# A change to a kernel

A Trainium2 kernel in Tile for eight cores. Each change is traced through the code before it is run; then its result is given, and at the end why.

## The inputs

From the reference program:

~~~python
kernel_name = 'mk_adaln_d1_jaxref_r8_5d3679'
~~~

The reference program's inputs, by name, type and shape, before any split over the cores:

~~~text
L0_attn_x: bfloat16 [4, 1024, 256]
L0_attn_ln1_w: bfloat16 [256]
L0_attn_in_proj_w: bfloat16 [4256, 256]
L0_attn_conv_w: bfloat16 [2176, 1, 4]
L0_attn_conv_b: bfloat16 [2176]
L0_attn_A_log: bfloat16 [32]
L0_attn_D_param: bfloat16 [32]
L0_attn_dt_bias: bfloat16 [32]
L0_attn_mnorm_w: bfloat16 [2048]
L0_attn_out_proj_w: bfloat16 [256, 2048]
L0_attn_ln2_w: bfloat16 [256]
L0_attn_mlp_in_w: bfloat16 [2048, 256]
L0_attn_mlp_out_w: bfloat16 [256, 1024]
L0_ffn_weight: bfloat16 [256, 256]
L0_ffn_rram_variation: bfloat16 [256, 256]
L0_c: bfloat16 [4, 256]
L0_wmod: bfloat16 [256, 1536]
~~~

## The kernel

This version passes the check below.

~~~python
import functools
from concourse import mybir
import concourse.bass as bass
from concourse.libnrt import (
    PhysicalAddress,
    get_dma_mask_from_physical,
    logical_to_physical_core_id,
    TRN2_NUM_CORES_PER_NODE,
)
from concourse.kernels.custom_comms.operand import DstId, remote_transfer
BF = mybir.dt.bfloat16
F32 = mybir.dt.float32
F16 = mybir.dt.float16
ALU = mybir.AluOpType
AF = mybir.ActivationFunctionType
AX = mybir.AxisListType
def input_shard_spec():
    ab = ("core_a", "core_b")
    return {
        "L0_attn_x": (ab, None, None),
        "L0_c": (ab, None),
        "L0_attn_A_log": ("hbm",),
        "L0_attn_D_param": ("hbm",),
        "L0_attn_dt_bias": ("hbm",),
        "L0_attn_mnorm_w": ("hbm",),
        "L0_attn_out_proj_w": (None, "hbm"),
    }
@functools.cache
def _phys(slot):
    return [
        logical_to_physical_core_id(lg, slot, trn_type="TRN2")
        for lg in range(TRN2_NUM_CORES_PER_NODE)
    ]
def _route(arm, rank_to):
    ph = _phys(arm.node_id_4 & 1)
    lg = ph.index(arm.pa.phys)
    dst = ph[lg - lg % 8 + rank_to]
    pa = PhysicalAddress.from_phys(dst)
    return DstId(rid=pa.rid, pnc=pa.pnc), get_dma_mask_from_physical(arm.pa.phys, dst)
def _mask_to(arm, rank_from, rank_to):
    ph = _phys(arm.node_id_4 & 1)
    lg = ph.index(arm.pa.phys)
    base = lg - lg % 8
    return get_dma_mask_from_physical(ph[base + rank_from], ph[base + rank_to])
def _rank(arm):
    ph = _phys(arm.node_id_4 & 1)
    return ph.index(arm.pa.phys) % 8
def kernel(tc, ins, outs):
    nc = tc.nc
    V, S, G, T = nc.vector, nc.scalar, nc.gpsimd, nc.tensor
    i_ = {k.replace("L0_attn_", "").replace("L0_ffn_", "").replace("L0_", ""): v for k, v in ins.items()}
    pid = nc.sync.partition_id()
    q = pid % 2
    from contextlib import ExitStack
    ENG = mybir.EngineType
    es = ExitStack()
    with es:
        es.enter_context(tc.manual_schedule(engines={ENG.PE, ENG.Activation, ENG.DVE, ENG.Pool, ENG.SP}))
        P = es.enter_context(tc.sbuf_pool(name="const", bufs=1))
        W1 = es.enter_context(tc.sbuf_pool(name="w1", bufs=1))
        W2 = es.enter_context(tc.sbuf_pool(name="w2", bufs=2))
        W4 = es.enter_context(tc.sbuf_pool(name="w4", bufs=7))
        XSP = es.enter_context(tc.sbuf_pool(name="xs", bufs=1))
        PG = es.enter_context(tc.psum_pool(name="pg", bufs=2))
        PX = es.enter_context(tc.psum_pool(name="px", bufs=3))
        PY = es.enter_context(tc.psum_pool(name="py", bufs=2))
        PD = es.enter_context(tc.psum_pool(name="pd", bufs=1))
        def pg(name="pg", dt=F32, n=512):
            return PG.tile([128, n], dt, name=name, tag="pg")
        BLK = [(0, 512), (512, 256), (768, 256)]
        NB = len(BLK)
        x = i_["x"]
        xT = XSP.tile([128, 2, 1024], BF, name="xT", tag="XS2")
        ipw = i_["in_proj_w"]
        wx = P.tile([128, 2, 1024], BF, name="wx")
        wz = P.tile([128, 2, 1024], BF, name="wz")
        wbc = P.tile([128, 2, 128], BF, name="wbc")
        wdt = P.tile([128, 2, 16], BF, name="wdt")
        wmod = XSP.tile([128, 2, 1536], BF, name="wmod", tag="XS3")
        wmv = i_["wmod"][:, :].rearrange("(k p) n -> p k n", p=128)
        hv = P.tile([16, 2], BF, name="hv")
        cw = P.tile([128, 9, 4], BF, name="cw")
        cb = P.tile([128, 9], BF, name="cb")
        cwd, cbd = i_["conv_w"], i_["conv_b"]
        wo = P.tile([128, 8, 256], BF, name="wo")
        wmi = P.tile([128, 2, 2048], BF, name="wmi")
        wmo = P.tile([128, 8, 256], BF, name="wmo")
        wf = W1.tile([128, 2, 256], BF, name="wf")
        wr = W1.tile([128, 2, 256], BF, name="wr")
        xown = [P.tile([128, 2, n // 2], BF, name="xown%d" % i) for i, (_, n) in enumerate(BLK)]
        hown = [P.tile([128, 2, n // 2], BF, name="hown%d" % i) for i, (_, n) in enumerate(BLK)]
        def vecload(name, src, cols, eng):
            t = P.tile([128, cols], BF, name=name)
            eng.dma_start(out=t[:], in_=src.rearrange("(k p) -> p k", p=128))
            return t
        nc.sync.dma_start_transpose(out=xT[:, :, 0:512], in_=x[0, 0:512, :])
        c_sb = vecload("c_sb", i_["c"][0, :], 2, nc.scalar)
        nc.scalar.dma_start(out=wmod[:, :, 0:512], in_=wmv[:, :, 0:512])
        nc.sync.dma_start_transpose(out=xT[:, :, 512:1024], in_=x[0, 512:1024, :])
        ln1 = vecload("ln1", i_["ln1_w"][:], 2, nc.scalar)
        nc.sync.dma_start_transpose(out=wbc[:], in_=ipw[4096:4224, :])
        nc.sync.dma_start_transpose(out=wdt[:], in_=ipw[bass.ds(q * 16 + 4224, 16), :])
        nc.scalar.dma_start(out=cw[:, 8, :], in_=cwd[2048:2176, :, :].rearrange("p o t -> p (o t)"))
        nc.scalar.dma_start(out=cb[:, 8:9], in_=cbd[2048:2176].unsqueeze(1))
        nc.sync.dma_start_transpose(out=wx[:], in_=ipw[bass.ds(q * 1024 + 2048, 1024), :])
        nc.sync.dma_start(out=hv[:, 0:1], in_=i_["A_log"][:].unsqueeze(1))
        nc.sync.dma_start(out=hv[:, 1:2], in_=i_["dt_bias"][:].unsqueeze(1))
        nc.sync.dma_start(
            out=cw[:, 0:8, :],
            in_=cwd[bass.ds(q * 1024, 1024), :, :].rearrange("(k p) o t -> p k (o t)", p=128),
        )
        nc.sync.dma_start(
            out=cb[:, 0:8], in_=cbd[bass.ds(q * 1024, 1024)].rearrange("(k p) -> p k", p=128)
        )
        nc.sync.dma_start_transpose(out=wz[:], in_=ipw[bass.ds(q * 1024, 1024), :])
        for i, (t0, n) in enumerate(BLK):
            nc.sync.dma_start(out=xown[i][:], in_=xT[:, :, bass.ds(q * (n // 2) + t0, n // 2)])
        S.preload_act_table_set("natural_log_exp_and_others")
        onesm = P.tile([128, 128], BF, name="onesm")
        V.memset(onesm[:], 1.0 / 256.0)
        epsc = P.tile([128, 2], F32, name="epsc")
        V.memset(epsc[:, 0:1], 1e-5)
        V.memset(epsc[:, 1:2], 1e-19)
        ident = P.tile([128, 128], BF, name="ident")
        V.memset(ident[:], 1.0)
        G.affine_select(
            out=ident[:], in_=ident[:], pattern=[[1, 128]], compare_op=ALU.is_equal,
            fill=0.0, base=0, channel_multiplier=-1,
        )
        cenm = P.tile([128, 2, 128], BF, name="cenm")
        V.memset(cenm[:, 0, :], -1.0 / 256.0)
        V.tensor_tensor(out=cenm[:, 1, :], in0=ident[:], in1=onesm[:], op=ALU.subtract)
        ones1 = P.tile([128, 128], BF, name="ones1")
        V.memset(ones1[:], 1.0)
        caus = P.tile([128, 64], F32, name="caus")
        G.memset(caus[:], 1.0)
        for hf in range(2):
            G.affine_select(
                out=caus[64 * hf : 64 * hf + 64, :], in_=caus[64 * hf : 64 * hf + 64, :],
                pattern=[[1, 64]], compare_op=ALU.is_ge, fill=0.0, base=0, channel_multiplier=-1,
            )
        rmask = P.tile([128, 8, 64], BF, name="rmask")
        G.memset(rmask[:], 1.0)
        G.memset(rmask[:, :, 0:1], 0.0)
        KL8 = P.tile([128, 8, 192], F16, name="KL8")
        MV8 = P.tile([128, 16, 8, 64], F16, name="MV8")
        dgz = nc.dram_tensor("dgz", [2, 16, 16, 16, 64], F16)
        KL = [KL8[:, 4 * g : 4 * g + 4, :] for g in range(2)]
        mk = P.tile([128, 64], F16, name="mk")
        mt = P.tile([128, 64], F16, name="mt")
        G.memset(mk[96:128, :], -20000.0)
        G.affine_select(out=mk[96:128, :], in_=mk[96:128, :], pattern=[[1, 64]], compare_op=ALU.is_ge,
                        fill=0.0, base=-2, channel_multiplier=-2)
        G.memset(mt[96:128, :], 1.0)
        G.affine_select(out=mt[96:128, :], in_=mt[96:128, :], pattern=[[1, 64]], compare_op=ALU.is_ge,
                        fill=0.0, base=0, channel_multiplier=-2)
        G.affine_select(out=mt[96:128, :], in_=mt[96:128, :], pattern=[[-1, 64]], compare_op=ALU.is_ge,
                        fill=0.0, base=1, channel_multiplier=2)
        G.memset(MV8[64:96, :, :, :].rearrange("p a b c -> p (a b c)").bitcast(F32), 0.0)
        for g in range(2):
            nc.sync.dma_start(
                out=dgz[:, :, :, 8 * g : 8 * g + 8, :].rearrange("r q h c t -> (r q) h c t"), in_=MV8[64:96, :, :, :]
            )
        for g in range(2):
            G.memset(KL[g].rearrange("p a b -> p (a b)").bitcast(F32), 0.0)
            G.memset(KL[g][64:96, :, :], 1.0)
            G.tensor_copy(out=KL[g][96:128, :, 64:128], in_=mk[96:128, :].unsqueeze(1).to_broadcast([32, 4, 64]))
        mhi = P.tile([128, 1], F32, name="mhi")
        mlo = P.tile([128, 1], F32, name="mlo")
        selr = P.tile([128, 16], F16, name="selr")
        idv = ident[:].rearrange("p (g e h) -> p g e h", e=2, h=16)
        V.tensor_reduce(out=mhi[:], in_=idv[:, :, 0, :], axis=AX.XY, op=ALU.add)
        V.tensor_reduce(out=mlo[:], in_=idv[:, :, 1, :], axis=AX.XY, op=ALU.add)
        V.tensor_reduce(
            out=selr[:], in_=ident[:].rearrange("p (g h) -> p h g", h=16), axis=AX.X, op=ALU.max
        )
        G.tensor_copy(out=MV8[0:64, :, 0, :], in_=selr[0:64, :].unsqueeze(2).to_broadcast([64, 16, 64]))
        G.tensor_copy(out=MV8[96:128, :, 0, :], in_=mt[96:128, :].unsqueeze(1).to_broadcast([32, 16, 64]))
        for r0, r1 in ((0, 64), (96, 128)):
            v = MV8[r0:r1, :, :, :].rearrange("p a b c -> p (a b c)").bitcast(F32).rearrange("p (a b c) -> p a b c", a=16, b=8)
            for c in range(1, 8):
                G.tensor_copy(out=v[:, :, c, :], in_=v[:, :, 0, :])
        xn = P.tile([128, 2, 1024], BF, name="xn")
        xTs = P.tile([128, 2, 4, 8, 2, 64], BF, name="xTs")
        BT = P.tile([128, 1024], BF, name="BT")
        GC = P.tile([128, 2, 1024], BF, name="GC")
        sz = P.tile([128, 8, 1024], BF, name="sz")
        mod = P.tile([128, 12], F32, name="mod")
        ca1 = P.tile([128, 2], F32, name="ca1")
        sc = P.tile([128, 2], BF, name="sc")
        cf = P.tile([128, 2], F32, name="cf")
        def modcols(j0, j1):
            mp = pg("mp")
            for j in range(j0, j1):
                for kt in range(2):
                    T.matmul(
                        mp[:, j : j + 1], lhsT=wmod[:, kt, 128 * j : 128 * j + 128],
                        rhs=sc[:, kt : kt + 1], start=(kt == 0), stop=(kt == 1),
                    )
            V.tensor_copy(out=mod[:, j0:j1], in_=mp[:, j0:j1])
        def f32vec(name, src, cols):
            t = P.tile([128, cols], F32, name=name)
            V.tensor_copy(out=t[:], in_=src)
            return t
        def rsqrt(out, src, scale):
            lv = W1.tile([128, src.shape[-1]], F32, name="lv", tag="lv")
            S.activation(out=lv[:], in_=src, func=AF.Ln, bias=epsc[:, 0:1], scale=scale)
            S.activation(out=out, in_=lv[:], func=AF.Exp, scale=-0.5)
        nrm = [{}, {}]
        def n1(b):
            d = nrm[b]
            tk = slice(512 * b, 512 * b + 512)
            mean = pg("mean")
            for kt in range(2):
                T.matmul(mean[:], lhsT=onesm[:], rhs=xT[:, kt, tk], start=(kt == 0), stop=(kt == 1))
            d["xc"] = xc = W2.tile([128, 2, 512], BF, name="xc", tag="dty")
            d["sq"] = sq = W1.tile([128, 2, 512], BF, name="sq", tag="s%d" % b)
            for kt in range(2):
                V.tensor_tensor(out=xc[:, kt, :], in0=xT[:, kt, tk], in1=mean[:], op=ALU.subtract)
                S.activation(out=sq[:, kt, :], in_=xc[:, kt, :], func=AF.Square)
        def n2(b):
            d = nrm[b]
            xc, sq = d["xc"], d["sq"]
            var = pg("var")
            for kt in range(2):
                T.matmul(var[:], lhsT=onesm[:], rhs=sq[:, kt, :], start=(kt == 0), stop=(kt == 1))
            rs = W2.tile([128, 512], BF, name="rs")
            rsqrt(rs[:], var[:], 1.0)
            V.tensor_tensor(out=xc[:], in0=xc[:], in1=rs[:].unsqueeze(1).to_broadcast([128, 2, 512]), op=ALU.mult)
        def n3(b):
            d = nrm[b]
            xc = d["xc"]
            d["sq2"] = sq2 = W1.tile([128, 2, 512], BF, name="sq2", tag="s%d" % (2 + b))
            d["hT"] = hT = W1.tile([128, 2, 512], BF, name="hT", tag="s%d" % (4 + b))
            for kt in range(2):
                V.tensor_scalar(
                    out=hT[:, kt, :], in0=xc[:, kt, :], scalar1=ca1[:, kt : kt + 1],
                    scalar2=mod[:, kt : kt + 1], op0=ALU.mult, op1=ALU.add,
                )
                S.activation(out=sq2[:, kt, :], in_=hT[:, kt, :], func=AF.Square)
        def n4(b):
            d = nrm[b]
            hT, sq2 = d["hT"], d["sq2"]
            tk = slice(512 * b, 512 * b + 512)
            var2 = pg("var2")
            for kt in range(2):
                T.matmul(var2[:], lhsT=onesm[:], rhs=sq2[:, kt, :], start=(kt == 0), stop=(kt == 1))
            rs2 = W2.tile([128, 512], BF, name="rs2", tag="rs")
            rsqrt(rs2[:], var2[:], 1.0)
            V.tensor_tensor(
                out=xn[:, :, tk], in0=hT[:], in1=rs2[:].unsqueeze(1).to_broadcast([128, 2, 512]), op=ALU.mult
            )
            for i, (t0, n) in enumerate(BLK):
                if t0 // 512 == b:
                    nc.sync.dma_start(out=hown[i][:], in_=hT[:, :, bass.ds(q * (n // 2) + t0 % 512, n // 2)])
        V.tensor_scalar(out=cf[:], in0=c_sb[:], scalar1=-1.0, scalar2=80.0, op0=ALU.mult, op1=ALU.min)
        S.activation(out=cf[:], in_=cf[:], func=AF.Exp)
        n1(0)
        n1(1)
        V.tensor_scalar(out=cf[:], in0=cf[:], scalar1=1.0, scalar2=None, op0=ALU.add)
        V.reciprocal(out=cf[:], in_=cf[:])
        V.tensor_tensor(out=sc[:], in0=cf[:], in1=c_sb[:], op=ALU.mult)
        modcols(0, 4)
        V.tensor_scalar(out=ca1[:], in0=mod[:, 2:4], scalar1=1.0, scalar2=None, op0=ALU.add)
        n2(0)
        n3(0)
        ln1f = f32vec("ln1f", ln1[:], 2)
        for w in (wbc, wdt):
            for kt in range(2):
                V.tensor_scalar(out=w[:, kt, :], in0=w[:, kt, :], scalar1=ln1f[:, kt : kt + 1], scalar2=None, op0=ALU.mult)
        wdt8 = P.tile([128, 2, 8, 16], BF, name="wdt8")
        V.tensor_copy(out=wdt8[:], in_=wdt[:].unsqueeze(2).to_broadcast([128, 2, 8, 16]))
        wB2 = P.tile([128, 2, 2, 64], BF, name="wB2")
        wC2 = P.tile([128, 2, 2, 64], BF, name="wC2")
        V.tensor_copy(out=wB2[:], in_=wbc[:, :, 0:64].unsqueeze(2).to_broadcast([128, 2, 2, 64]))
        V.tensor_copy(out=wC2[:], in_=wbc[:, :, 64:128].unsqueeze(2).to_broadcast([128, 2, 2, 64]))
        halo = P.tile([128, 10, 3], BF, name="halo")
        dW = P.tile([128, 10, 4, 128], BF, name="dW", tag="big")
        dup = P.tile([128, 2, 2, 64], BF, name="dup")
        sel16 = P.tile([16, 8, 16], BF, name="sel16")
        cvec = P.tile([128, 5], BF, name="cvec")
        bcf = P.tile([128, 12], F32, name="bcf")
        Alog, dtb = bcf[:, 10:11], bcf[:, 11:12]
        V.tensor_copy(out=dup[:, 0, :, :], in_=ident[:, 0:64].unsqueeze(1).to_broadcast([128, 2, 64]))
        V.tensor_copy(out=dup[:, 1, :, :], in_=ident[:, 64:128].unsqueeze(1).to_broadcast([128, 2, 64]))
        V.tensor_copy(out=sel16[:], in_=ident[0:16, 0:16].unsqueeze(1).to_broadcast([16, 8, 16]))
        V.tensor_copy(out=cvec[:, 0:4], in_=cw[:, 8, :])
        V.tensor_copy(out=cvec[:, 4:5], in_=cb[:, 8:9])
        vp = pg("vp")
        for i in range(2):
            T.matmul(vp[:, 5 * i : 5 * i + 5], lhsT=dup[:, i, :, :].rearrange("p a b -> p (a b)"), rhs=cvec[:], start=True, stop=True)
        T.matmul(vp[:, 10:12], lhsT=sel16[:].rearrange("p a b -> p (a b)"), rhs=hv[:], start=True, stop=True)
        V.tensor_copy(out=bcf[:], in_=vp[:, 0:12])
        cwf = f32vec("cwf", cw[:].rearrange("p a b -> p (a b)"), 36)
        cbf = f32vec("cbf", cb[:, 0:8], 8)
        def conv_w(k, t):
            return bcf[:, 5 * (k - 8) + t : 5 * (k - 8) + t + 1] if k >= 8 else cwf[:, 4 * k + t : 4 * k + t + 1]
        def conv_b(k):
            return bcf[:, 5 * (k - 8) + 4 : 5 * (k - 8) + 5] if k >= 8 else cbf[:, k : k + 1]
        def diag(k, eng=None):
            for t in range(4):
                (eng or V).tensor_scalar(out=dW[:, k, t, :], in0=ident[:], scalar1=conv_w(k, t), scalar2=None, op0=ALU.mult)
        diag(8)
        n4(0)
        n2(1)
        diag(9)
        n3(1)
        n4(1)
        Dv = P.tile([128, 8], BF, name="Dv")
        for e in range(2):
            nc.sync.dma_start(
                out=Dv[64 * e : 64 * e + 64, :],
                in_=i_["D_param"][:].rearrange("(k e) -> e k", e=2)[e : e + 1, :].to_broadcast([64, 8]),
            )
        nc.sync.dma_start(out=wmod[:, :, 512:1536], in_=wmv[:, :, 512:1536])
        mnw = vecload("mnw", i_["mnorm_w"][:], 8, nc.sync)
        ln2 = vecload("ln2", i_["ln2_w"][:], 2, nc.sync)
        nc.sync.dma_start_transpose(out=wo[:], in_=i_["out_proj_w"][:, :])
        nc.sync.dma_start_transpose(out=wmi[:], in_=i_["mlp_in_w"][:, :])
        nc.sync.dma_start_transpose(out=wmo[:], in_=i_["mlp_out_w"][:, :])
        nc.sync.dma_start_transpose(out=wf[:], in_=i_["weight"][:, :])
        nc.sync.dma_start_transpose(out=wr[:], in_=i_["rram_variation"][:, :])
        negA = P.tile([128, 1], F32, name="negA")
        cvn = [0]
        def cvt():
            cvn[0] += 1
            k = cvn[0] % 6
            if k < 3:
                return PX.tile([128, 512], F32, name="cv", tag="dps")
            if k < 5:
                return PY.tile([128, 512], F32, name="cv", tag="yp")
            return PD.tile([128, 512], F32, name="cv", tag="sp")
        def proj(lhs, tk, name):
            p = cvt() if name == "pZ" else pg(name)
            for kt in range(2):
                T.matmul(p[:], lhsT=lhs(kt), rhs=xn[:, kt, tk], start=(kt == 0), stop=(kt == 1))
            return p
        def pre(k, b):
            tk = slice(512 * b, 512 * b + 512)
            if k < 8:
                p = proj(lambda kt: wx[:, kt, 128 * k : 128 * k + 128], tk, "pX")
            else:
                w = wB2 if k == 8 else wC2
                p = proj(lambda kt: w[:, kt, :, :].rearrange("p a b -> p (a b)"), tk, "pB")
            U = W4.tile([128, 515], BF, name="U", tag="U")
            if b == 0:
                V.memset(U[:, 0:3], 0.0)
            else:
                V.tensor_copy(out=U[:, 0:3], in_=halo[:, k, :])
            V.tensor_copy(out=U[:, 3:515], in_=p[:])
            if b == 0:
                V.tensor_copy(out=halo[:, k, :], in_=U[:, 512:515])
            return U
        def conv(k, b, U):
            p = cvt()
            for t in range(4):
                T.matmul(p[:], lhsT=dW[:, k, t, :], rhs=U[:, t : t + 512], start=(t == 0), stop=(t == 3))
            tk = slice(512 * b, 512 * b + 512)
            if k < 8:
                S.activation(
                    out=xTs[:, b, k % 4, :, k // 4, :], in_=p[:].rearrange("p (c s) -> p c s", s=64),
                    func=AF.Silu, bias=conv_b(k),
                )
            elif k == 8:
                S.activation(out=BT[:, tk], in_=p[:], func=AF.Silu, bias=conv_b(8))
            else:
                S.activation(out=GC[64:128, 0, tk], in_=p[64:128, :], func=AF.Silu, bias=conv_b(9)[64:128, :])
                S.activation(out=GC[0:64, 1, tk], in_=p[0:64, :], func=AF.Silu, bias=conv_b(9)[0:64, :])
        def zpart(b, k):
            tk = slice(512 * b, 512 * b + 512)
            p = proj(lambda kt: wz[:, kt, 128 * k : 128 * k + 128], tk, "pZ")
            S.activation(out=sz[:, k, tk], in_=p[:], func=AF.Silu)
        XS = [None, None]
        def xtrans(b):
            XS[b] = [
                XSP.tile([128, 4, 8, 128], BF, name="XS%d" % (2 * b + a), tag="XS%d" % (2 * b + a)) for a in range(2)
            ]
            for a in range(2):
                nc.sync.dma_start_transpose(
                    out=XS[b][a][:].rearrange("p k c f -> p (k c) f"),
                    in_=xTs[:, b, :, :, :, :].rearrange("p k c a s -> p (k c a s)"),
                )
        dts = [{}, {}]
        def dt1(b):
            d = dts[b]
            tk = slice(512 * b, 512 * b + 512)
            dp = pg("dp")
            for kt in range(2):
                T.matmul(dp[:], lhsT=wdt8[:, kt, :, :].rearrange("p a b -> p (a b)"), rhs=xn[:, kt, tk], start=(kt == 0), stop=(kt == 1))
            d["y"] = y = W2.tile([128, 512], F32, name="dty", tag="dty")
            ay = W1.tile([128, 512], F32, name="day", tag="s%d" % b)
            S.activation(out=y[:], in_=dp[:], func=AF.Relu, bias=dtb)
            S.activation(out=ay[:], in_=dp[:], func=AF.Abs, bias=dtb)
            S.activation(out=ay[:], in_=ay[:], func=AF.Exp, scale=-1.0)
            S.activation(out=ay[:], in_=ay[:], func=AF.Ln, bias=1.0)
            G.tensor_tensor(out=y[:], in0=y[:], in1=ay[:], op=ALU.add)
            d["da"] = da = W1.tile([128, 512], F32, name="dda", tag="s%d" % (4 + b))
            G.tensor_scalar(out=da[:], in0=y[:], scalar1=negA[:], scalar2=-80.0, op0=ALU.mult, op1=ALU.max)
        def dt2(b):
            d = dts[b]
            y = d["y"]
            S.activation(out=y[32:64, :], in_=y[32:64, :], func=AF.Ln, bias=epsc[32:64, 1:2])
        def dt3(b):
            d = dts[b]
            y, da = d["y"], d["da"]
            cum = W1.tile([128, 512], F32, name="cum", tag="s%d" % (2 + b))
            V.tensor_tensor_scan(cum[:], rmask[:].rearrange("p a b -> p (a b)"), da[:], 0.0, op0=ALU.mult, op1=ALU.add)
            G.tensor_scalar(out=y[0:32, :], in0=cum[0:32, :], scalar1=-1.0, scalar2=None, op0=ALU.mult)
            G.tensor_copy(out=y[64:96, :], in_=cum[64:96, :])
            hi = W4.tile([128, 515], F16, name="hi", tag="U")
            G.tensor_copy(out=hi[0:96, 0:512], in_=y[0:96, :])
            G.tensor_tensor(out=y[0:96, :], in0=y[0:96, :], in1=hi[0:96, 0:512], op=ALU.subtract)
            G.tensor_scalar(out=y[0:96, :], in0=y[0:96, :], scalar1=mlo[0:96, :], scalar2=None, op0=ALU.mult)
            vt = P.tile([128, 512], F16, name="val%d" % b)
            d["v"] = vt
            d["hi"] = hi
            del hi
        def dt4(b):
            d = dts[b]
            vt, hi, y = d["v"], d["hi"], d["y"]
            V.scalar_tensor_tensor(out=vt[0:96, :], in0=hi[0:96, 0:512], scalar=mhi[0:96, :], in1=y[0:96, :], op0=ALU.mult, op1=ALU.add)
        def fill(g, n=1):
            vt = dts[g // 2]["v"]
            g2 = 4 * (g % 2)
            sl = slice(64 * g2, 64 * g2 + 256 * n)
            G.tensor_copy(out=KL8[0:64, g2 : g2 + 4 * n, 64:128], in_=vt[0:64, sl].rearrange("p (c s) -> p c s", s=64))
            for r in range(2):
                nc.sync.dma_start(
                    out=dgz[r, :, :, 4 * g : 4 * g + 4 * n, :].rearrange("q h c t -> (q h) c t")[0:256:17, :, :],
                    in_=vt[64 + 16 * r : 80 + 16 * r, sl].rearrange("p (c s) -> p c s", s=64),
                )
            nc.sync.dma_start(
                out=MV8[64:96, :, g2 : g2 + 4 * n, :],
                in_=dgz[:, :, :, 4 * g : 4 * g + 4 * n, :].rearrange("r q h c t -> (r q) h c t"),
            )
        Btok = P.tile([128, 16, 64], BF, name="Btok")
        def gpart(b):
            gps = pg("gps")
            bps = PG.tile([128, 8, 64], BF, name="bps", tag="pg")
            for c8 in range(8):
                c = 8 * b + c8
                ck = slice(64 * c, 64 * c + 64)
                for hf in range(2):
                    T.matmul(
                        gps[64 * hf : 64 * hf + 64, 64 * c8 : 64 * c8 + 64], lhsT=BT[0:64, ck], rhs=GC[0:64, 1, ck],
                        start=True, stop=True, skip_group_check=True,
                    )
            for c8 in range(8):
                c = 8 * b + c8
                ck = slice(64 * c, 64 * c + 64)
                for hf in range(2):
                    T.transpose(bps[64 * hf : 64 * hf + 64, c8, :], BT[0:64, ck], ident[0:64, 0:64])
            V.tensor_copy(out=Btok[:, 8 * b : 8 * b + 8, :], in_=bps[:])
            tk = slice(512 * b, 512 * b + 512)
            for hf in range(2):
                rows = slice(64 * hf, 64 * hf + 64)
                V.tensor_tensor(
                    out=GC[rows, hf, tk].rearrange("p (c s) -> p c s", s=64),
                    in0=gps[rows, :].rearrange("p (c s) -> p c s", s=64),
                    in1=caus[rows, :].unsqueeze(1).to_broadcast([64, 8, 64]), op=ALU.mult,
                )
        Dvf = P.tile([128, 8], F32, name="Dvf")
        dD = P.tile([128, 8, 128], BF, name="dD")
        ln2f = P.tile([128, 2], F32, name="ln2f")
        mnf = P.tile([128, 8], F32, name="mnf")
        cb1 = P.tile([128, 2], F32, name="cb1")
        ga = P.tile([128, 2], F32, name="ga")
        gt = P.tile([128, 2], F32, name="gt")
        scb = P.tile([128, 2, 128], BF, name="scb")
        gbr = P.tile([128, 256], F32, name="gbr")
        wfin = P.tile([128, 2, 256], BF, name="wfin")
        def guard(out, src, tmp):
            V.tensor_scalar(out=tmp, in0=src, scalar1=0.0, scalar2=2.0, op0=ALU.is_ge, op1=ALU.mult)
            V.scalar_tensor_tensor(out=out, in0=src, scalar=-1.0, in1=src, op0=ALU.mult, op1=ALU.max)
            V.tensor_scalar(out=out, in0=out, scalar1=0.25, scalar2=None, op0=ALU.max)
            V.scalar_tensor_tensor(out=out, in0=tmp, scalar=-1.0, in1=out, op0=ALU.add, op1=ALU.mult)
        def late(i):
            if i == 0:
                V.tensor_copy(out=Dvf[:], in_=Dv[:])
                V.tensor_copy(out=ln2f[:], in_=ln2[:])
                V.tensor_copy(out=mnf[:], in_=mnw[:])
                for k in range(4):
                    V.tensor_scalar(out=dD[:, k, :], in0=ident[:], scalar1=Dvf[:, k : k + 1], scalar2=None, op0=ALU.mult)
            elif i == 1:
                for k in range(4, 8):
                    V.tensor_scalar(out=dD[:, k, :], in0=ident[:], scalar1=Dvf[:, k : k + 1], scalar2=None, op0=ALU.mult)
            elif i == 3:
                modcols(4, 12)
                V.tensor_scalar(out=cb1[:], in0=mod[:, 8:10], scalar1=1.0, scalar2=None, op0=ALU.add)
                guard(ga[:], mod[:, 4:6], gt[:])
                V.tensor_copy(out=scb[:], in_=sc[:].unsqueeze(2).to_broadcast([128, 2, 128]))
            elif i == 4:
                gp = pg("gp")
                for kt in range(2):
                    T.matmul(gp[:, 0:256], lhsT=scb[:, kt, :], rhs=wmod[:, kt, 1280:1536], start=(kt == 0), stop=(kt == 1))
                gbt = W1.tile([128, 256], F32, name="gbt", tag="s0")
                gbs = W1.tile([128, 256], F32, name="gbs", tag="s1")
                V.tensor_copy(out=gbs[:], in_=gp[:, 0:256])
                guard(gbr[:], gbs[:], gbt[:])
            elif i == 5:
                for k in range(4):
                    V.tensor_scalar(out=wo[:, k, :], in0=wo[:, k, :], scalar1=mnf[:, k : k + 1], scalar2=None, op0=ALU.mult)
            elif i == 6:
                for k in range(4, 8):
                    V.tensor_scalar(out=wo[:, k, :], in0=wo[:, k, :], scalar1=mnf[:, k : k + 1], scalar2=None, op0=ALU.mult)
            elif i == 7:
                V.tensor_scalar(out=wmi[:, 0, :], in0=wmi[:, 0, :], scalar1=ln2f[:, 0:1], scalar2=None, op0=ALU.mult)
            elif i == 8:
                V.tensor_scalar(out=wmi[:, 1, :], in0=wmi[:, 1, :], scalar1=ln2f[:, 1:2], scalar2=None, op0=ALU.mult)
        def late_ffn():
            wq = W1.tile([128, 2, 256], F32, name="wq", tag="s4")
            wq2 = W1.tile([128, 2, 256], F32, name="wq2", tag="s5")
            G.tensor_scalar(out=wq[:], in0=wf[:], scalar1=0.2, scalar2=0.6, op0=ALU.is_gt, op1=ALU.mult)
            G.tensor_scalar(out=wq2[:], in0=wf[:], scalar1=-0.2, scalar2=-0.6, op0=ALU.is_lt, op1=ALU.mult)
            G.tensor_tensor(out=wq[:], in0=wq[:], in1=wq2[:], op=ALU.add)
            G.tensor_tensor(out=wq[:], in0=wq[:], in1=wr[:], op=ALU.add)
            return wq
        S.activation(out=negA[:], in_=Alog, func=AF.Exp)
        G.tensor_scalar(out=negA[:], in0=negA[:], scalar1=-1.0, scalar2=None, op0=ALU.mult)
        dt1(0)
        dt1(1)
        dt2(0)
        dt2(1)
        S.preload_act_table_set("silu_and_others")
        order = [8, 9, 0, 4, 1, 5, 2, 6, 3, 7]
        prev = None
        for kt in range(2):
            V.tensor_scalar(out=wx[:, kt, :], in0=wx[:, kt, :], scalar1=ln1f[:, kt : kt + 1], scalar2=None, op0=ALU.mult)
        for i, k in enumerate(order):
            cur = (k, 0, pre(k, 0))
            if i + 2 < len(order):
                diag(order[i + 2])
            if prev:
                conv(*prev)
            prev = cur
            if i == 4:
                dt3(0)
            if i == 6:
                dt3(1)
            if i == 9:
                dt4(0)
                fill(0, 2)
        conv(*prev)
        xtrans(0)
        for kt in range(2):
            V.tensor_scalar(out=wz[:, kt, :], in0=wz[:, kt, :], scalar1=ln1f[:, kt : kt + 1], scalar2=None, op0=ALU.mult)
        prev = None
        for i, k in enumerate(order):
            cur = (k, 1, pre(k, 1))
            if prev:
                conv(*prev)
            prev = cur
            if i == 2:
                dt4(1)
                wq = late_ffn()
            late(i)
        conv(*prev)
        xtrans(1)
        gpart(0)
        for k in range(8):
            zpart(0, k)
        V.scalar_tensor_tensor(
            out=wfin[:], in0=wq[:], scalar=0.5, in1=gbr[:].unsqueeze(1).to_broadcast([128, 2, 256]),
            op0=ALU.mult, op1=ALU.mult,
        )
        gpart(1)
        for k in range(8):
            zpart(1, k)
        hFs = [P.tile([128, 512], F32, name="hF%d" % i) for i in range(2)]
        hG = P.tile([128, 512], F32, name="hG")
        front = {}
        AX_AT = {0: (3,), 1: (4,), 2: (5,), 3: (6,), 4: (7, 8), 5: (9,), 6: (10,), 7: (11,), 8: (12, 13), 9: (14, 15)}
        HGV = (8, 9, 10)
        def f_decay(c):
            kl = KL[c // 4 % 2]
            E = W1.tile([128, 2, 512], BF, name="E", tag="s%d" % (c % 3))
            for a in range(2):
                dps = PX.tile([128, 512], F32, name="dps", tag="dps")
                lh = kl[:, c % 4, 64:192] if a == 0 else kl[:, c % 4, 0:128]
                T.matmul(
                    dps[:], lhsT=lh, rhs=MV8[:, 8 * a : 8 * a + 8, c % 8, :],
                    start=True, stop=True,
                )
                S.activation(out=E[:, a, :], in_=dps[:], func=AF.Exp)
            front[c] = {"E": E}
        aSs = P.tile([128, 16, 8], F32, name="aSs")
        dNs = P.tile([128, 16, 8], F32, name="dNs")
        aXs = {}
        def f_small(g, n=1):
            p = PX.tile([128, 2, 4 * n, 8], F32, name="small", tag="dps")
            for a in range(2):
                for c in range(4 * n):
                    cc = 4 * (g % 2) + c
                    lh = KL8[:, cc, 64:192] if a == 0 else KL8[:, cc, 0:128]
                    T.matmul(p[:, a, c, :], lhsT=lh, rhs=MV8[:, 8 * a : 8 * a + 8, cc, 63], start=True, stop=True)
            for a in range(2):
                for t, so in ((aSs, 64 * a), (dNs, 64 - 64 * a)):
                    S.activation(out=t[so : so + 64, 4 * g : 4 * g + 4 * n, :], in_=p[so : so + 64, a, :, :], func=AF.Exp)
        def f_mask(c):
            d = front[c]
            ck = slice(64 * c, 64 * c + 64)
            d["M"] = M = W1.tile([128, 2, 8, 64], BF, name="M", tag="s%d" % (3 + c % 2))
            V.tensor_tensor(
                out=M[:], in0=d["E"][:].rearrange("p a (j t) -> p a j t", t=64),
                in1=GC[:, :, ck].unsqueeze(2).to_broadcast([128, 2, 8, 64]), op=ALU.mult,
            )
        def f_scale(c):
            if c < 15:
                b, c8 = divmod(c, 8)
                aXs[c] = W4.tile([128, 515], BF, name="aX", tag="U")
                aX = aXs[c][:, 0:512].rearrange("p (a b) -> p a b", b=64)
                G.tensor_tensor(
                    out=aX.rearrange("p (k e) f -> p k e f", e=2),
                    in0=XS[b][0][:, :, c8, :].rearrange("p k (e f) -> p k e f", e=2),
                    in1=aSs[:, c, :].rearrange("p (k e) -> p k e", e=2).unsqueeze(3).to_broadcast([128, 4, 2, 64]), op=ALU.mult,
                )
        def chunk_back(c):
            b, c8 = divmod(c, 8)
            d = front.pop(c)
            M, dN = d["M"], dNs[:, c, :]
            ck = slice(64 * c, 64 * c + 64)
            if c < 15:
                aXt = aXs.pop(c)
                aX = aXt[:, 0:512].rearrange("p (a b) -> p a b", b=64)
                sp = PD.tile([128, 512], F32, name="sp", tag="sp")
                T.matmul(sp[64:128, :], lhsT=Btok[0:64, c, :], rhs=aX[0:64, :, :].rearrange("p a b -> p (a b)"), start=True, stop=True)
                T.matmul(sp[0:64, :], lhsT=Btok[64:128, c, :], rhs=aX[64:128, :, :].rearrange("p a b -> p (a b)"), start=True, stop=True)
                hF = hFs[c % 2]
                if c > 0:
                    (V if c in HGV else G).tensor_tensor(
                        out=hG[:].rearrange("p (j f) -> p j f", f=64), in0=hFs[1 - c % 2][:].rearrange("p (j f) -> p j f", f=64),
                        in1=dN.unsqueeze(2).to_broadcast([128, 8, 64]), op=ALU.mult,
                    )
                for ca in AX_AT.get(c, ()):
                    f_scale(ca)
                if c > 0:
                    V.tensor_tensor(out=hF[:], in0=hG[:], in1=sp[:], op=ALU.add)
                else:
                    V.tensor_copy(out=hF[:], in_=sp[:])
                nb, n8 = divmod(c + 1, 8)
                hv4 = hF[:].rearrange("p (k f) -> p k f", f=128)
                S.activation(out=XS[nb][0][64:128, :, n8, :], in_=hv4[64:128], func=AF.Copy)
                S.activation(out=XS[nb][1][0:64, :, n8, :], in_=hv4[0:64], func=AF.Copy)
            yp = PY.tile([128, 8, 64], F32, name="yp", tag="yp")
            for k in range(8):
                T.matmul(yp[:, k, :], lhsT=dD[:, k, :], rhs=xTs[:, b, k % 4, c8, k // 4, :], start=(k == 0), stop=False, skip_group_check=True)
            for k in range(8):
                a, jj = divmod(k, 4)
                for e in range(2):
                    j = 2 * jj + e
                    T.matmul(
                        yp[64 * e : 64 * e + 64, k, :], lhsT=XS[b][a][:, jj, c8, 64 * e : 64 * e + 64], rhs=M[:, a, j, :],
                        start=False, stop=True, skip_group_check=True,
                    )
            d["yp"] = yp
            return yp
        gd = P.tile([64, 1024], BF, name="gd")
        def chunk_out(c, yp):
            b, c8 = divmod(c, 8)
            ck = slice(64 * c, 64 * c + 64)
            V.tensor_tensor(out=sz[:, :, ck], in0=yp[:], in1=sz[:, :, ck], op=ALU.mult)
        def chunk_sq(c):
            ck = slice(64 * c, 64 * c + 64)
            p = pg("gram")
            for k in range(8):
                T.matmul(p[0:64, 0:64], lhsT=sz[:, k, ck], rhs=sz[:, k, ck], start=(k == 0), stop=(k == 7))
            V.tensor_tensor(out=gd[:, ck], in0=p[0:64, 0:64], in1=ident[0:64, 0:64], op=ALU.mult)
        st = [P.tile([128, 2, 3, n // 2], BF, name="st%d" % i) for i, (_, n) in enumerate(BLK)]
        rv = [P.tile([128, 3, n // 2], BF, name="rv%d" % i) for i, (_, n) in enumerate(BLK)]
        own = [P.tile([128, 3, n // 2], BF, name="own%d" % i) for i, (_, n) in enumerate(BLK)]
        fin = [P.tile([128, n // 256, 256], BF, name="fin%d" % i) for i, (_, n) in enumerate(BLK)]
        gat = [nc.dram_tensor("gat%d" % i, [8, n // 256, 128, 256], BF) for i, (_, n) in enumerate(BLK)]
        pos = {}
        def out_o(i, o, h=None):
            t0, n = BLK[i]
            if h != 1:
                pos[i, o] = pg("po")
            p = pos[i, o]
            for k in range(8) if h is None else range(4 * h, 4 * h + 4):
                T.matmul(p[:, 0:n], lhsT=wo[:, k, 128 * o : 128 * o + 128], rhs=sz[:, k, t0 : t0 + n], start=(k == 0), stop=(k == 7))
            if h != 0:
                S.activation(out=st[i][:, :, o, :], in_=p[:, 0:n].rearrange("p (u t) -> p u t", u=2), func=AF.Copy)
        def out_ss(i):
            t0, n = BLK[i]
            p = pg("pss")
            T.matmul(p[:, 0:n], lhsT=ones1[0:64, :], rhs=gd[:, t0 : t0 + n], start=True, stop=True)
            V.tensor_copy(out=st[i][:, :, 2, :], in_=p[:, 0:n].rearrange("p (u t) -> p u t", u=2))
        def exchange(i):
            sem = coll.sems[i]
            for arm in tc.SwitchCoreId([ENG.Pool], n=512):
                r = _rank(arm)
                dst, mask = _route(arm, r ^ 1)
                coll.remote_dma_fused(
                    [remote_transfer(dst_ids=[dst], dma_engine_mask=mask, remote_sem=sem.sem,
                                     src=st[i][:, 1 - r % 2, :, :], dst=rv[i][:])]
                )
                coll.wait_inc(sem, bin(_mask_to(arm, r ^ 1, r)).count("1"), acquire=[rv[i][:]])
            nc.sync.dma_start(out=own[i][:], in_=st[i][:, bass.ds(q, 1), :, :].squeeze(1))
        def mm2(p, lhs, rhs, n):
            for kt in range(n):
                T.matmul(p, lhsT=lhs(kt), rhs=rhs(kt), start=(kt == 0), stop=(kt == n - 1))
        def alloc(i):
            flats = [
                XSP.tile([128, 4096], BF, name="pb%d_%d" % (i, t), tag="XS%d" % t) for t in ((0, 1), (2,), (3,))[i]
            ]
            known = {}
            pos = [0]
            def get(name, dt, *shape):
                if name not in known:
                    n = 1
                    for k in shape:
                        n *= k
                    n *= 2 if dt == F32 else 1
                    if pos[0] % 4096 + n > 4096:
                        pos[0] += 4096 - pos[0] % 4096
                    known[name] = flats[pos[0] // 4096][:, pos[0] % 4096 : pos[0] % 4096 + n]
                    pos[0] += n
                v = known[name]
                v = v.bitcast(F32) if dt == F32 else v
                return v.rearrange("p (a b) -> p a b", a=shape[0]) if len(shape) == 2 else v
            return get
        def post(i):
            m = BLK[i][1] // 2
            al = alloc(i)
            tot = al("tot", BF, 3, m)
            V.tensor_tensor(out=tot[:], in0=own[i][:], in1=rv[i][:], op=ALU.add)
            rsm = al("rsm", BF, m)
            rsqrt(rsm[:], tot[:, 2, :], 1.0 / 2048.0)
            yield
            xr = al("xr", BF, 2, m)
            V.tensor_tensor(out=xr[:], in0=tot[:, 0:2, :], in1=rsm[:].unsqueeze(1).to_broadcast([128, 2, m]), op=ALU.mult)
            V.tensor_tensor(out=xr[:], in0=xr[:], in1=hown[i][:], op=ALU.add)
            sq = al("sqp", BF, 2, m)
            S.activation(out=sq[:], in_=xr[:], func=AF.Square)
            yield
            p = pg("pv")
            mm2(p[:, 0:m], lambda k: onesm[:], lambda k: sq[:, k, :], 2)
            rsx = al("rsx", BF, m)
            rsqrt(rsx[:], p[:, 0:m], 1.0)
            xn2 = al("xn2", BF, 2, m)
            V.tensor_tensor(out=xn2[:], in0=xr[:], in1=rsx[:].unsqueeze(1).to_broadcast([128, 2, m]), op=ALU.mult)
            yield
            hg = al("hg", BF, 8, m)
            w = 512 // m
            gt_ = {}
            def gmm(k0):
                if i == 1:
                    p1 = PX.tile([128, 512], F32, name="pgate", tag="dps")
                    p2 = PX.tile([128, 512], F32, name="pup", tag="dps") if k0 == 0 else PD.tile([128, 512], F32, name="pup", tag="sp")
                elif i == 2 and k0 == 0:
                    p1 = PY.tile([128, 512], F32, name="pgate", tag="yp")
                    p2 = PY.tile([128, 512], F32, name="pup", tag="yp")
                else:
                    p1 = pg("pgate")
                    p2 = PX.tile([128, 512], F32, name="pup", tag="dps") if i == 0 else pg("pup")
                for k in range(k0, k0 + w):
                    sl = slice(m * (k - k0), m * (k - k0) + m)
                    mm2(p1[:, sl], lambda kt: wmi[:, kt, 128 * k : 128 * k + 128], lambda kt: xn2[:, kt, :], 2)
                for k in range(k0, k0 + w):
                    sl = slice(m * (k - k0), m * (k - k0) + m)
                    mm2(p2[:, sl], lambda kt: wmi[:, kt, 1024 + 128 * k : 1024 + 128 * k + 128], lambda kt: xn2[:, kt, :], 2)
                gt_[k0] = (p1, p2)
            def gact(k0):
                p1, p2 = gt_.pop(k0)
                sg = W2.tile([128, 512], BF, name="sg", tag="sg")
                S.activation(out=sg[:], in_=p1[:], func=AF.Silu)
                V.tensor_tensor(out=hg[:, k0 : k0 + w, :].rearrange("p a b -> p (a b)"), in0=p2[:], in1=sg[:], op=ALU.mult)
            xg = al("xg", BF, 2, m)
            for o in range(2):
                V.scalar_tensor_tensor(
                    out=xg[:, o, :], in0=xr[:, o, :], scalar=ga[:, o : o + 1], in1=xown[i][:, o, :],
                    op0=ALU.mult, op1=ALU.add,
                )
            if i == 1:
                gmm(0)
                gmm(4)
                yield
                gact(0)
                gact(4)
                yield
            else:
                for k0 in range(0, 8, w):
                    gmm(k0)
                    gact(k0)
                    if w == 4 or k0 % 4 == 2:
                        yield
            x1 = al("x1", BF, 2, m)
            p = pg("pmo")
            for o in range(2):
                mm2(p[:, m * o : m * o + m], lambda k: wmo[:, k, 128 * o : 128 * o + 128], lambda k: hg[:, k, :], 8)
            for o in range(2):
                V.scalar_tensor_tensor(
                    out=x1[:, o, :], in0=p[:, m * o : m * o + m], scalar=ga[:, o : o + 1], in1=xg[:, o, :],
                    op0=ALU.mult, op1=ALU.add,
                )
            yield
            pc = PY.tile([128, 2, m], F32, name="pc", tag="yp")
            for o in range(2):
                for kt in range(2):
                    T.matmul(pc[:, o, :], lhsT=cenm[:, int(o == kt), :], rhs=x1[:, kt, :], start=(kt == 0), stop=(kt == 1))
            sq = al("sqp", BF, 2, m)
            S.activation(out=sq[:], in_=pc[:], func=AF.Square)
            yield
            p = pg("pvar")
            mm2(p[:, 0:m], lambda k: onesm[:], lambda k: sq[:, k, :], 2)
            rsl = al("rsm", BF, m)
            rsqrt(rsl[:], p[:, 0:m], 1.0)
            h2 = al("h2", BF, 2, m)
            V.tensor_tensor(out=h2[:], in0=pc[:], in1=rsl[:].unsqueeze(1).to_broadcast([128, 2, m]), op=ALU.mult)
            yield
            for kt in range(2):
                V.tensor_scalar(
                    out=h2[:, kt, :], in0=h2[:, kt, :], scalar1=cb1[:, kt : kt + 1],
                    scalar2=mod[:, 6 + kt : 7 + kt], op0=ALU.mult, op1=ALU.add,
                )
            lt = al("lt", BF, 2, m)
            V.tensor_scalar(out=lt[:], in0=h2[:], scalar1=-0.33, scalar2=None, op0=ALU.is_lt)
            V.scalar_tensor_tensor(out=lt[:], in0=h2[:], scalar=0.33, in1=lt[:], op0=ALU.is_gt, op1=ALU.subtract)
            yield
            p = pg("pf")
            nt = m // 128
            for tt in range(nt):
                o = p[:, 256 * tt : 256 * tt + 256]
                for kt in range(2):
                    T.matmul(o[:, 128 * kt : 128 * kt + 128], lhsT=x1[:, kt, 128 * tt : 128 * tt + 128], rhs=ident[:], start=(tt == 0 and kt == 0), stop=False, skip_group_check=True)
                for kt in range(2):
                    T.matmul(o, lhsT=lt[:, kt, 128 * tt : 128 * tt + 128], rhs=wfin[:, kt, :], start=False, stop=(kt == 1), skip_group_check=True)
            V.tensor_copy(out=fin[i][:], in_=p[:, 0 : 256 * nt].rearrange("p (a b) -> p a b", a=nt))
        def gather(i):
            t0, n = BLK[i]
            nt = n // 256
            sem = coll.sems[NB + i]
            od = outs[0]
            nc.scalar.dma_start(out=gat[i][0, :, :, :].rearrange("t p d -> p t d"), in_=fin[i][:])
            for arm in tc.SwitchCoreId([ENG.Pool, ENG.SP], n=512):
                r = _rank(arm)
                if r:
                    dst, mask = _route(arm, 0)
                    for tt in range(nt):
                        coll.remote_dma_fused(
                            [remote_transfer(dst_ids=[dst], dma_engine_mask=mask, remote_sem=sem.sem,
                                             src=fin[i][:, tt, :], dst=gat[i][r, tt, :, :])]
                        )
                    continue
                cnt = nt * sum(bin(_mask_to(arm, k, 0)).count("1") for k in range(1, 8))
                coll.wait_inc(sem, cnt, acquire=[gat[i][:, :, :, :]])
                nc.sync.dma_start(
                    out=od[:, t0 : t0 + n, :],
                    in_=gat[i][:, :, :, :].rearrange("(b u) t p d -> b (u t p) d", u=2),
                )
        S.preload_act_table_set("natural_log_exp_and_others")
        f_small(0, 2)
        f_decay(0)
        f_mask(0)
        for c in range(3):
            f_scale(c)
        for a, rows in ((0, slice(64, 128)), (1, slice(0, 64))):
            V.memset(XS[0][a][rows, :, 0, :], 0.0)
        f_decay(1)
        coll = es.enter_context(
            tc.collective(
                replica_groups=[list(range(8))],
                shared_outs=[t[:] for t in rv] + [g[:, :, :, :] for g in gat], sems=2 * NB,
            )
        )
        gens = {}
        def step(i):
            if i not in gens:
                gens[i] = post(i)
            next(gens[i], None)
        def warm(n):
            p = PY.tile([128, 512], F32, name="warm", tag="yp")
            for _ in range(n):
                T.matmul(p[:], lhsT=ident[:], rhs=xn[:, 0, 0:512], start=True, stop=True)
        def after(c):
            if c == 1:
                fill(2)
            elif c == 3:
                f_small(2)
            elif c == 5:
                fill(3)
            elif c == 7:
                f_small(3)
            elif c == 8:
                out_o(0, 0)
            elif c == 9:
                out_ss(0)
                out_o(0, 1)
                exchange(0)
            elif c == 11:
                step(0)
            elif c == 12:
                out_ss(1)
                out_o(1, 0)
                step(0)
            elif c == 13:
                out_o(1, 1)
                step(0)
                S.preload_act_table_set("silu_and_others")
            elif c == 14:
                step(0)
            elif c == 15:
                exchange(1)
                step(0)
                chunk_sq(15)
        for c in range(16):
            if c + 2 < 16:
                f_decay(c + 2)
            yp = chunk_back(c)
            if c + 1 < 16:
                f_mask(c + 1)
            if c > 0:
                chunk_sq(c - 1)
            chunk_out(c, yp)
            after(c)
        SL, LN = "silu_and_others", "natural_log_exp_and_others"
        out_ss(2)
        out_o(2, 0)
        out_o(2, 1)
        exchange(2)
        for op in "0 0 L 1 0 1 0 1 1 0 g0 2 w 2 w 2 S 1 2 2 2 1 2 L 2 1 2 1 2 g2 1 1 g1".split():
            if op in "SL":
                S.preload_act_table_set(SL if op == "S" else LN)
            elif op == "w":
                warm(4)
            elif op[0] == "g":
                gather(int(op[1]))
            else:
                step(int(op))
~~~

## The check

Each version is built for the chip and then run in the instruction-level simulator with its race detector on. The run must end, and the outputs must be finite and agree with the reference within bounds. A version can fail by a data race, a semaphore race, a deadlock, NaN or inf, wrong values, a read of memory that it has not written, or a refusal by the build. The simulator fills memory that was never written with NaN and refuses most reads of bytes that still belong to an earlier tile. Tile gives a tile its slot at its first write; tiles of one tag take their slots in the order in which the code first writes them, while other ready work may be reordered; a deadlock over slots is found when the kernel is built.

## Change 1, to the kernel above

~~~diff
--- before.py
+++ after.py
@@ -737,6 +737,7 @@
             mm2(p[:, 0:m], lambda k: onesm[:], lambda k: sq[:, k, :], 2)
             rsx = al("rsx", BF, m)
             rsqrt(rsx[:], p[:, 0:m], 1.0)
+            yield
             xn2 = al("xn2", BF, 2, m)
             V.tensor_tensor(out=xn2[:], in0=xr[:], in1=rsx[:].unsqueeze(1).to_broadcast([128, 2, m]), op=ALU.mult)
             yield
@@ -868,8 +869,8 @@
             if i not in gens:
                 gens[i] = post(i)
             next(gens[i], None)
-        def warm(n):
-            p = PY.tile([128, 512], F32, name="warm", tag="yp")
+        def warm(n, late=False):
+            p = (PX if late else PY).tile([128, 512], F32, name="warm", tag="dps" if late else "yp")
             for _ in range(n):
                 T.matmul(p[:], lhsT=ident[:], rhs=xn[:, 0, 0:512], start=True, stop=True)
         def after(c):
@@ -896,12 +897,11 @@
             elif c == 13:
                 out_o(1, 1)
                 step(0)
-                S.preload_act_table_set("silu_and_others")
             elif c == 14:
                 step(0)
+                S.preload_act_table_set("silu_and_others")
             elif c == 15:
                 exchange(1)
-                step(0)
                 chunk_sq(15)
         for c in range(16):
             if c + 2 < 16:
@@ -918,11 +918,13 @@
         out_o(2, 0)
         out_o(2, 1)
         exchange(2)
-        for op in "0 0 L 1 0 1 0 1 1 0 g0 2 w 2 w 2 S 1 2 2 2 1 2 L 2 1 2 1 2 g2 1 1 g1".split():
+        for op in "0 0 L 1 0 1 0 2 1 1 0 2 1 0 2 w 2 0 g0 S 1 2 2 2 1 L W 2 1 W 2 W 1 2 2 g2 1 1 g1".split():
             if op in "SL":
                 S.preload_act_table_set(SL if op == "S" else LN)
             elif op == "w":
                 warm(4)
+            elif op == "W":
+                warm(4, True)
             elif op[0] == "g":
                 gather(int(op[1]))
             else:
~~~

### Trace

1. Hunks in order.
 - `post`: a new `yield` between `rsqrt(rsx[:], p[:, 0:m], 1.0)` and `xn2`. It touches PG tile `pv` and the flat slices `rsx` and `xn2`.
 - `warm(n, late=False)`: may take its tile from PX, tag `dps`, instead of PY, tag `yp`.
 - `after`: the silu preload moves from c=13 to the end of c=14; `step(0)` leaves c=15.
 - Tail string: new order, more steps, and an op `W` that calls `warm(4, True)`.

2. Does each generator finish before its gather? The segments are now s1 tot/rsm, s2 xr/sq, s3 pv/rsx, s4 xn2, s5 and s6 the gate work, s7 x1, s8 pc, s9 pvar/h2, s10 lt, s11 pf/fin. For i=0, w=512/256=2, with yields after k0=2 and k0=6. For i=1 there are two yields (gmm pair, gact pair); for i=2, w=4, one after each k0. All three need 11 calls.
 - Block 0: c=11,12,13,14 give 4. The tail before `g0` holds seven `0`s, total 11.
 - Block 2: ones before `g2` are 2, 2, 2, 2 (after w), 2 2 2, 2, 2, 2 2 = 11.
 - Block 1: 1, 1, 1 1, 1, 1 (after S), 1, 1, 1, 1 1 = 11 before `g1`.
 Each `fin[i]` is written ahead of its gather.

3. Does the new yield leave a PSUM tile open? `pv` is last read by the Ln inside `rsqrt`, before the yield. After it, `xn2` reads only `xr` and `rsx`, both slices of the flats with names of their own in `known`. Nothing else reuses `rsx`. The request order of `al` is unchanged, so for m=256 `hg` still jumps to 4096 and `lt` ends at 8192 exactly. No bytes move.

4. PX has three slots; who holds them? Block 1's s5 runs `gmm(0)` (PX, PX) and `gmm(4)` (PX, PD): all three `dps` slots and `sp` stay open until s6. Ops between: `0` (s10), `2` (s3, pg), `w`, `2` (s4), `0` (s11, pg), `g0`, `S`. Would `w` block there? It calls `warm(4)` with late False, so it takes `yp`. No `dps` tile is asked for until `gact(0)`, `gact(4)` have read theirs. The `W` ops come after that.

5. PY has two slots. Block 0's `pc` opens at s8 and closes at s9; between lie block 2 s1, block 1 s3 and s4, with only `pg`. Then `w` takes one slot and is never read. Block 2 s5 takes both for pgate/pup and reads them at once in `gact`. In the closing part, block 2 s8 and block 1 s8 hold both `pc` tiles together, and the `W` between s8 and s9 would have jammed on `yp`: it uses `dps`, where every earlier tile has had its last read. Block 2 s9 frees one, block 1 s9 the other. No cycle.

6. PG and PD: `po` and `pss` end with their copies; `pv`, `pmo`, `pvar`, `pf` each close inside one segment. Block 2 s6 takes both `pg` slots and reads them immediately. `sp` last served chunk 14 before block 1's `pup`.

7. Activation sets. c=11 s1 and c=13 s3 run Ln/Exp; `f_decay(15)` is issued at c=13, so no Exp follows the preload at c=14. The tail's `0 0` are s5, s6 with Silu. After `L`: rsqrt of blocks 1 (s1, s3), 2 (s1, s3) and 0 (s9). After `S`: block 1 s6, block 2 s5, s6. After the second `L`: s9 of blocks 2 and 1. Each function meets its set; the Trainium skill's ScalarE page warns that a missing one yields wrong values without a fault.

8. Block 2 s1 now comes earlier. Are its inputs ready? `exchange(2)` is traced before the loop, with `acquire=[rv[i][:]]` and the `own` DMA, so the add is ordered behind both. The peer's send precedes its own wait on Pool and depends on no tail step, so no cross-core cycle forms. Flats `pb1`/`pb2` reuse XS2/XS3 after chunk 15's last read.

9. New names: in `warm`, `late` is a parameter hiding the function only locally; that function's calls are elsewhere. `"W"` is not in `"SL"` and is tested before `step(int(op))`. The matmul operands `ident` and `xn` were written long before, and the output is 512 fp32, one bank.

10. Weighing: no fault found. The riskiest new access is `W`'s write to a `dps` slot; block 1's `gact(4)` before it, which empties those tiles, closes it. Forecast: it should pass.

Verdict before the run: it passes the check (chance of passing: 93 in 100).

### Result

The version passed the check.

## Why change 1 passed

A near version deadlocked:

~~~text
concourse.bass_interp.DeadlockException: Deadlock detected!
Tile warm_6334 (needed by I-6335, InstMatmult from kernel.py::875) is waiting for a slot of tag 'yp' of pool 'py' (bufs=2); all of that tag's slots are held by pc_6322, pc_6328.
If the tiles on a line above must be live at the same time, raise bufs= for their tag or give some of them another tag.
Core 0, ins I-6336, InstMatmult from kernel.py::875 deadlocked waiting for instruction I-6335, InstMatmult from kernel.py::875 to start in instruction I-6336
Core 0, ins I-6337, InstMatmult from kernel.py::875 deadlocked waiting for instruction I-6336, InstMatmult from kernel.py::875 to start in instruction I-6337
[cut]
~~~

From that version to this one:

~~~diff
--- before.py
+++ after.py
@@ -870,6 +870,6 @@
                 gens[i] = post(i)
             next(gens[i], None)
-        def warm(n):
-            p = PY.tile([128, 512], F32, name="warm", tag="yp")
+        def warm(n, late=False):
+            p = (PX if late else PY).tile([128, 512], F32, name="warm", tag="dps" if late else "yp")
             for _ in range(n):
                 T.matmul(p[:], lhsT=ident[:], rhs=xn[:, 0, 0:512], start=True, stop=True)
@@ -919,9 +919,11 @@
         out_o(2, 1)
         exchange(2)
-        for op in "0 0 L 1 0 1 0 2 1 1 0 2 1 0 2 w 2 0 g0 S 1 2 2 2 1 L w 2 1 w 2 w 1 2 2 g2 1 1 g1".split():
+        for op in "0 0 L 1 0 1 0 2 1 1 0 2 1 0 2 w 2 0 g0 S 1 2 2 2 1 L W 2 1 W 2 W 1 2 2 g2 1 1 g1".split():
             if op in "SL":
                 S.preload_act_table_set(SL if op == "S" else LN)
             elif op == "w":
                 warm(4)
+            elif op == "W":
+                warm(4, True)
             elif op[0] == "g":
                 gather(int(op[1]))
~~~

The place most likely to break is the second `W`. In `L W 2 1 W 2 W 1`, the steps `2` and `1` run block 2's and block 1's eighth segments. Each writes `pc = PY.tile([128, 2, m], F32, name="pc", tag="yp")`, and `py` has two slots. Each `pc` is read again by the `h2` multiply in the ninth segment, so both slots are held when the second warm-up is issued.

The near version asked there for `PY` with tag `yp`. Its message names exactly that: `warm_6334` waits for tag `yp`, all slots held by `pc_6322` and `pc_6328`. The `h2` multiplies that would free the slots need `rsl`, which comes from the ninth segments' `pvar` matmuls. Those matmuls follow the warm-up in the code on the same engine, `ENG.PE`, which `tc.manual_schedule` lists. The message shows later matmuls waiting for I-6335 to start, so the slots are never freed and the wait is a deadlock.

`p = (PX if late else PY).tile(...)` moves the three `W` calls to `dps`, three slots. Block 1's `gmm(0)` and `gmm(4)` filled those slots, but `gact(0)` and `gact(4)` read them earlier, in the step `1` after `S`. The lowercase `w` runs while those three are still open and keeps `yp`; block 0's `pc` was already read in its ninth segment.

On a chip. No chip run of this version is shown, and a pass in the simulator leaves that open.

The trace in hindsight. Step 5 decided it: it predicted the jam on `yp` that the near version's message shows. Step 4 supplies the other half, that the lowercase `w` must stay off `dps`. Recounted and right: eleven calls per block, seven `0`s in the tail, `lt` ending at 8192.

Step 8 is false in "precedes its own wait on Pool". `coll.wait_inc` by default executes nothing and holds no engine; later accesses to the `rv[i]` named in `acquire=` wait for the count. The conclusion that the add is ordered behind arrival stands.

Step 10 credits `gact(4)` alone; `gact(0)` frees two of the three slots. Step 7's order of sets is right, but it leaves out that, by the same page of the Trainium skill, the compiler back end normally puts a load before every activation that needs one. The pass settles the earlier block 2 start for the simulator only; nothing shown says that the simulator would notice a wrong table set.

To carry over. When an interleaving of generator steps is reordered, list at each inserted tile which tiles of its tag are still awaiting a later read, and count them against `bufs`. Check a replacement tag in the same way at every place the helper is called.
